# A change to a kernel

A Trainium2 kernel in Tile for eight cores. Each change is traced through the code before it is run; then its result is given, and at the end why.

## The inputs

The reference program's inputs, by name, type and shape, before any split over the cores:

~~~text
L0_attn_x: bfloat16 [8, 1024, 256]
L0_attn_W_kv_down: bfloat16 [256, 128]
L0_attn_W_k_up: bfloat16 [128, 256]
L0_attn_W_v_up: bfloat16 [128, 256]
L0_attn_W_q: bfloat16 [256, 256]
L0_attn_W_q_rope: bfloat16 [256, 32]
L0_attn_W_k_rope: bfloat16 [128, 32]
L0_attn_W_o: bfloat16 [256, 256]
L0_ffn_wqkv: bfloat16 [2, 256, 1536]
L0_ffn_q_scale: bfloat16 [2, 64]
L0_ffn_k_scale: bfloat16 [2, 64]
L0_ffn_wo: bfloat16 [2, 512, 256]
L0_ffn_ln_g: bfloat16 [2, 256]
L0_ffn_ln_b: bfloat16 [2, 256]
L0_ffn_w1: bfloat16 [2, 256, 1364]
L0_ffn_b1: bfloat16 [2, 1364]
L0_ffn_w2: bfloat16 [2, 682, 256]
L0_ffn_b2: bfloat16 [2, 256]
~~~

## The kernel

This version passes the check below.

~~~python
import math
from contextlib import ExitStack
import numpy as np
import ml_dtypes
from concourse import mybir
import concourse.bass as bass
from concourse.libnrt import logical_to_physical_core_id, get_dma_mask_from_physical, PhysicalAddress
BF = mybir.dt.bfloat16
F32 = mybir.dt.float32
I32 = mybir.dt.int32
A = mybir.ActivationFunctionType
O = mybir.AluOpType
AX = mybir.AxisListType
PSUM = bass.MemoryType.PSUM
NBLK, W, D = 8, 1024, 256
NC_ = 4
C = 256
HT = 114
HID = 682
LNS = 40
S1S = 1.0 / math.sqrt(48.0)
NEGBIG = -3.0e38
SAFE_BOUND = 60.0
LNSET = "natural_log_exp_and_others"
NOSYNC = mybir.DependencyInfo(mybir.DependencyClass.NoSync, mybir.DependencyReason.DATA)
def input_shard_spec():
    return {"L0_attn_x": (("core_a", "core_b", "hbm"), None, None)}
def _bf(a):
    return np.ascontiguousarray(a.astype(ml_dtypes.bfloat16))
CM_ID, CM_SH, CM_CA, CM_EB, CM_QE, CM_RE, CM_S4, CM_N = 0, 128, 256, 384, 512, 544, 576, 704
def _consts():
    t = np.arange(W, dtype=np.float64)
    inv = 1.0 / 10000.0 ** (np.arange(0, 32, 2) / 32.0)
    fr = np.outer(inv, t)
    c16, s16 = np.cos(fr), np.sin(fr)
    rope = np.stack([np.concatenate([c16] * 4, 0), np.concatenate([s16] * 4, 0)], 1)
    half = np.arange(0, 64, 2, dtype=np.float64)
    inv = 1.0 / 10000.0 ** (half / 64.0)
    fr = np.outer(inv, t)
    base = (half + 0.4 * 64) / (1.4 * 64)
    sc = base[:, None] ** ((t[None, :] - W // 2) / 64.0)
    c, s = np.cos(fr), np.sin(fr)
    xp = np.stack([c * sc, s * sc, c / sc, s / sc], 1)
    xp = np.concatenate([xp] * 4, 0)
    cm = np.zeros((128, CM_N), np.float64)
    cm[:, CM_ID:CM_ID + 128] = np.eye(128)
    cm[:, CM_SH:CM_SH + 128] = np.eye(128, k=1)
    cm[127, CM_CA] = 1.0
    for p in range(128):
        cm[p, CM_EB + 32 * (p // 32):CM_EB + 32 * (p // 32) + 32] = 1.0
    for t_ in range(2):
        for p in range(128):
            cm[p, CM_QE + 16 * t_ + 8 * t_ + p // 16] = 1.0
    cm[0:32, CM_RE:CM_RE + 16] = 1.0
    cm[32:64, CM_RE + 16:CM_RE + 32] = 1.0
    cm[0, CM_S4:CM_S4 + 128] = 1.0
    return _bf(rope), _bf(xp), _bf(cm)
class Act:
    def __init__(self, tc, sc):
        self.tc, self.sc = tc, sc
        self.reset()
    def reset(self):
        self.head, self.seg, self.pending = None, [], False
    def rec(self, r):
        ins = r.ins
        if self.pending and self.seg:
            for i in self.seg:
                self.tc.add_manual_dep(ins, i.name, NOSYNC, reason="act order")
            self.head, self.seg, self.pending = ins, [ins], False
        else:
            self.pending = False
            if self.head is not None:
                self.tc.add_manual_dep(ins, self.head.name, NOSYNC, reason="act order")
            self.seg.append(ins)
        return r
    def fence(self):
        self.pending = True
    def act(self, *a, **k):
        return self.rec(self.sc.activation(*a, **k))
    def copy(self, *a, **k):
        return self.sc.copy(*a, **k)
def kernel(tc, ins, outs):
    nc = tc.nc
    v, g, sc, pe, sy = nc.vector, nc.gpsimd, nc.scalar, nc.tensor, nc.sync
    act = Act(tc, sc)
    out = outs[0]
    pid = nc.partition_id()
    rope_np, xp_np, cm_np = _consts()
    rope_d = nc.inline_tensor(rope_np, name="rope_tab")
    xp_d = nc.inline_tensor(xp_np, name="xpos_tab")
    cm_d = nc.inline_tensor(cm_np, name="cmat")
    es = ExitStack()
    pool = lambda name, bufs, **k: es.enter_context(tc.tile_pool(name=name, bufs=bufs, **k))
    cst = pool("cst", 1)
    psS = pool("psS", 2, space=PSUM)
    psM = pool("psM", 4, space=PSUM)
    def mm(shape=(128, 512), dt=F32, nm="mm"):
        return psM.tile(list(shape), dt, name=nm, tag="mm")
    early = tc.tile_pool(name="early", bufs=1)
    ea = early.__enter__()
    X = cst.tile([128, NBLK, D], BF, name="X")
    xr = ins["L0_attn_x"][0].rearrange("(b p) d -> p b d", p=128)
    cm = cst.tile([128, CM_N], BF, name="cm")
    wkd = ea.tile([128, 2, 128], BF, name="wkd")
    wqr = ea.tile([128, 2, 64], BF, name="wqr")
    wkr = ea.tile([128, 64], BF, name="wkr")
    wq = ea.tile([128, 2, 256], BF, name="wq")
    wku = ea.tile([128, 256], BF, name="wku")
    rope = ea.tile([64, 2, W], BF, name="rope")
    wvu = ea.tile([128, 256], BF, name="wvu")
    qsr = ea.tile([1, 4, 64], BF, name="qsr")
    xp = cst.tile([128, 4, W], BF, name="xp")
    wo0 = cst.tile([128, 2, 256], BF, name="wo_s1")
    b1r = ea.tile([1, 2, 1364], BF, name="b1r")
    b2r = ea.tile([1, 2, 256], BF, name="b2r")
    lgb = ea.tile([4, 256], BF, name="lgb")
    wst, LW = [], [{}, {}]
    wkv_r = [ins["L0_ffn_wqkv"][l].rearrange("(k p) c -> p k c", p=128) for l in range(2)]
    sc.dma_start(out=cm[:], in_=cm_d[:, :])
    sy.dma_start(out=X[:, 0:4], in_=xr[:, 0:4])
    sy.dma_start(out=X[:, 4:8], in_=xr[:, 4:8])
    sc.dma_start(out=wkd[:], in_=ins["L0_attn_W_kv_down"].rearrange("(k p) c -> p k c", p=128))
    sy.dma_start(out=wqr[:, :, 0:32], in_=ins["L0_attn_W_q_rope"].rearrange("(k p) c -> p k c", p=128))
    sy.dma_start(out=wkr[:, 0:32], in_=ins["L0_attn_W_k_rope"][:, :])
    sy.dma_start(out=wku[:], in_=ins["L0_attn_W_k_up"][:, :])
    sy.dma_start(out=wq[:], in_=ins["L0_attn_W_q"].rearrange("(k p) c -> p k c", p=128))
    sy.dma_start(out=rope[:], in_=rope_d[:, :, :])
    sy.dma_start(out=qsr[:, 0:2].rearrange("p l d -> p (l d)"), in_=ins["L0_ffn_q_scale"].rearrange("l d -> (l d)").unsqueeze(0))
    sy.dma_start(out=qsr[:, 2:4].rearrange("p l d -> p (l d)"), in_=ins["L0_ffn_k_scale"].rearrange("l d -> (l d)").unsqueeze(0))
    sy.dma_start(out=xp[:], in_=xp_d[:, :, :])
    sy.dma_start(out=wvu[:], in_=ins["L0_attn_W_v_up"][:, :])
    for l in range(2):
        wst.append(ea.tile([128, 2, 1024], BF, name=f"wst{l}"))
        sy.dma_start(out=wst[l][:], in_=wkv_r[l][:, :, 0:1024])
    sy.dma_start(out=b1r[:].rearrange("p l c -> p (l c)"), in_=ins["L0_ffn_b1"].rearrange("l c -> (l c)").unsqueeze(0))
    sy.dma_start(out=b2r[:].rearrange("p l c -> p (l c)"), in_=ins["L0_ffn_b2"].rearrange("l c -> (l c)").unsqueeze(0))
    sy.dma_start(out=lgb[0:2], in_=ins["L0_ffn_ln_g"][:, :])
    sy.dma_start(out=lgb[2:4], in_=ins["L0_ffn_ln_b"][:, :])
    sy.dma_start(out=wo0[:], in_=ins["L0_attn_W_o"].rearrange("(k p) c -> p k c", p=128))
    for l in range(2):
        d = LW[l]
        d["wv"] = cst.tile([128, 2, 512], BF, name=f"wv{l}")
        sy.dma_start(out=d["wv"][:], in_=wkv_r[l][:, :, 1024:1536])
        d["wo"] = cst.tile([128, 4, 256], BF, name=f"wo{l}")
        sy.dma_start(out=d["wo"][:], in_=ins["L0_ffn_wo"][l].rearrange("(k p) c -> p k c", p=128))
        d["w1"] = cst.tile([128, 2, 1364], BF, name=f"w1{l}")
        sy.dma_start(out=d["w1"][:], in_=ins["L0_ffn_w1"][l].rearrange("(k p) c -> p k c", p=128))
        d["w2"] = cst.tile([HT, 6, 256], BF, name=f"w2{l}")
        sy.dma_start(out=d["w2"][:, 0:5], in_=ins["L0_ffn_w2"][l, 0:5 * HT].rearrange("(k p) c -> p k c", p=HT))
        sy.dma_start(out=d["w2"][0:HID - 5 * HT, 5], in_=ins["L0_ffn_w2"][l, 5 * HT:HID])
    ident = cm[:, CM_ID:CM_ID + 128]
    warm = psS.tile([128, 2, 512], F32, name="warm", tag="S")
    for i in range(14):
        pe.matmul(warm[:, i % 2], lhsT=ident, rhs=cm[:, 0:512], start=True, stop=True)
    act.rec(sc.preload_act_table_set(LNSET))
    epst = cst.tile([128, 3], F32, name="epst")
    g.memset(epst[:, 0:1], 1e-5)
    g.memset(epst[:, 1:2], 0.5 * LNS * math.log(2.0))
    g.memset(epst[:, 2:3], 1e-35)
    ones = cst.tile([1, 256], BF, name="ones")
    g.memset(ones[:], 1.0)
    wqp = cst.tile([128, 2, 4, 128], BF, name="wqp")
    wkp = cst.tile([128, 4, 2, 128], BF, name="wkp")
    g.memset(wqp[:], 0.0)
    g.memset(wkp[:], 0.0)
    va = cst.tile([128, NBLK, 16, 17], BF, name="va")
    g.memset(va[:, :, :, 16:17], 1.0)
    v.tensor_scalar_mul(wqr[:, :, 32:48], wqr[:, :, 16:32], -1.0)
    v.tensor_copy(wqr[:, :, 48:64], wqr[:, :, 0:16])
    v.tensor_scalar_mul(wkr[:, 32:48], wkr[:, 16:32], -1.0)
    v.tensor_copy(wkr[:, 48:64], wkr[:, 0:16])
    def ln_rstd(p, mv, nb, nm):
        r = p.tile([128, nb], F32, name=f"rs{nm}", tag=f"rs{nm}")
        act.act(r[:], mv, A.Ln, bias=epst[:, 0:1])
        act.act(r[:], r[:], A.Exp, scale=-0.5)
        return r
    qsx = ea.tile([1, 4, 2, 4, 32], BF, name="qsx")
    for a in range(4):
        g.tensor_copy(qsx[:, a], qsr[:, a].rearrange("p (h d) -> p h d", h=2).unsqueeze(2).to_broadcast((1, 2, 4, 32)))
    QS = []
    for l in range(2):
        p = mm((128, 4), F32, "prep")
        for qk in range(2):
            for hf in range(2):
                pe.matmul(p[:, 2 * qk + hf:2 * qk + hf + 1],
                          lhsT=qsx[:, 2 * qk + l, hf].rearrange("p r d -> p (r d)"),
                          rhs=ones[:, 0:1], start=True, stop=True)
        qs = cst.tile([128, 8], F32, name=f"qs{l}")
        v.tensor_copy(qs[:, 0:4], p[:])
        v.tensor_scalar_mul(qs[:, 4:8], p[:], -1.0)
        QS.append(qs)
    xT = cst.tile([128, 2, W], BF, name="xT")
    ckv = cst.tile([128, W], BF, name="ckv")
    rp = cst.tile([64, W], BF, name="rp")
    mx = ea.tile([32, 2], F32, name="mx")
    mxk = ea.tile([32, 2], F32, name="mxk")
    for hf4 in range(2):
        cs = slice(512 * hf4, 512 * hf4 + 512)
        st = ea.tile([128, 4, 6], F32, name="st", tag=f"st{hf4}")
        mv = ea.tile([128, 4, 2], F32, name="mv", tag=f"mv{hf4}")
        for b in range(4):
            v.bn_stats(st[:, b], X[:, 4 * hf4 + b])
            v.bn_aggr(mv[:, b], st[:, b])
        r = ln_rstd(ea, mv[:, :, 1], 4, f"a{hf4}")
        xn = ea.tile([128, 4, D], BF, name="xn", tag=f"xn{hf4}")
        p = mm((128, 2, 512), BF, "tp")
        for b in range(4):
            v.tensor_scalar(xn[:, b], X[:, 4 * hf4 + b], mv[:, b, 0:1], r[:, b:b + 1], O.subtract, O.mult)
            for k in range(2):
                pe.transpose(p[:, k, b * 128:(b + 1) * 128], xn[:, b, k * 128:(k + 1) * 128], ident)
        v.tensor_copy(xT[:, :, cs], p[:])
        p = mm()
        for k in range(2):
            pe.matmul(p[:], lhsT=wkd[:, k], rhs=xT[:, k, cs], start=k == 0, stop=k == 1)
        act.copy(ckv[:, cs], p[:])
        rr = psS.tile([128, 2, 512], F32, name="rr", tag="S")
        for hf in range(2):
            for k in range(2):
                pe.matmul(rr[0:32, hf], lhsT=wqr[:, k, 32 * hf:32 * hf + 32], rhs=xT[:, k, cs], start=k == 0, stop=k == 1)
            pe.matmul(rr[32:64, hf], lhsT=wkr[:, 32 * hf:32 * hf + 32], rhs=ckv[:, cs], start=True, stop=True)
        t12 = ea.tile([64, 2, 512], BF, name="t12", tag=f"t12{hf4}")
        v.tensor_mul(t12[:], rr[0:64], rope[:, :, cs])
        v.tensor_add(rp[:, cs], t12[:, 0], t12[:, 1])
        sq = ea.tile([128, 5, 512], BF, name="sq", tag=f"sq{hf4}")
        g.tensor_mul(sq[0:64, 4], rp[:, cs], rp[:, cs])
        for t in range(2):
            p = mm()
            pe.matmul(p[:], lhsT=wku[:, t * 128:(t + 1) * 128], rhs=ckv[:, cs], start=True, stop=True)
            act.act(sq[:, 2 + t], p[:], A.Square)
            p = mm()
            for k in range(2):
                pe.matmul(p[:], lhsT=wq[:, k, t * 128:(t + 1) * 128], rhs=xT[:, k, cs], start=k == 0, stop=k == 1)
            act.act(sq[:, t], p[:], A.Square)
        for i, m_ in ((0, mx), (1, mxk)):
            p = mm((32, 512), F32, "ssq")
            for t in range(2):
                pe.matmul(p[0:16], lhsT=cm[:, CM_QE + 16 * t:CM_QE + 16 * t + 16], rhs=sq[:, 2 * i + t], start=t == 0, stop=False)
            pe.matmul(p[0:16], lhsT=cm[0:64, CM_RE + 16 * i:CM_RE + 16 * i + 16], rhs=sq[0:64, 4], start=False, stop=True)
            v.tensor_reduce(m_[0:16, hf4:hf4 + 1], p[0:16], AX.X, O.max)
    mxb = ea.tile([16, 2], BF, name="mxb")
    v.tensor_tensor(mxb[:, 0:1], mx[0:16, 0:1], mx[0:16, 1:2], O.max)
    v.tensor_tensor(mxb[:, 1:2], mxk[0:16, 0:1], mxk[0:16, 1:2], O.max)
    p = mm((1, 2, 16), F32, "fl")
    for i in range(2):
        pe.matmul(p[:, i], lhsT=mxb[:, i:i + 1], rhs=ident[0:16, 0:16], start=True, stop=True)
    fr = ea.tile([1, 64], F32, name="fr")
    v.tensor_copy(fr[:, 0:32], p[:].rearrange("p a b -> p (a b)"))
    v.tensor_mul(fr[:, 32:48], fr[:, 0:16], fr[:, 16:32])
    v.tensor_reduce(fr[:, 48:49], fr[:, 32:48], AX.X, O.max)
    v.tensor_scalar_mul(fr[:, 48:49], fr[:, 48:49], (S1S / SAFE_BOUND) ** 2)
    qs2 = ea.tile([1, 4, 64], F32, name="qs2")
    g.tensor_mul(qs2[:], qsr[:], qsr[:])
    v.tensor_reduce(fr[:, 49:53], qs2[:], AX.X, O.max)
    v.tensor_mul(fr[:, 53:55], fr[:, 49:51], fr[:, 51:53])
    v.tensor_scalar_mul(fr[:, 53:55], fr[:, 53:55], (8.0 / SAFE_BOUND) ** 2)
    v.tensor_reduce(fr[:, 55:56], fr[:, 53:55], AX.X, O.max)
    v.tensor_tensor(fr[:, 56:57], fr[:, 55:56], fr[:, 48:49], O.max)
    flag = cst.tile([1, 1], I32, name="flag")
    v.tensor_scalar(flag[:], fr[:, 56:57], 1.0, None, O.is_gt)
    for b in range(0, NBLK, 2):
        p = mm((128, 2, 256))
        for i in range(2):
            pe.matmul(p[:, i], lhsT=ckv[:, (b + i) * 128:(b + i + 1) * 128], rhs=wvu[:], start=True, stop=True)
        v.tensor_copy(va[:, b:b + 2, :, 0:16], p[:].rearrange("p b (h d) -> p b h d", d=16))
    for e in range(2):
        for k in range(2):
            v.tensor_copy(wqp[:, k, :, 64 * e:64 * e + 32], wq[:, k].rearrange("p (t e d) -> p e t d", e=2, d=32)[:, e])
        for m in range(2):
            v.tensor_copy(wkp[:, :, m, 64 * e + 16 * m:64 * e + 16 * m + 16],
                          wku[:].rearrange("p (t e m d) -> p e m t d", e=2, m=2, d=16)[:, e, m])
    for l in range(2):
        d = LW[l]
        d["wp"] = cst.tile([128, 2, 2, 2, 2, 128], BF, name=f"wp{l}")
        for k in range(2):
            for qk in range(2):
                for gr in range(2):
                    c0 = qk * 512 + gr * 256
                    v.tensor_copy(d["wp"][:, k, qk, gr].rearrange("p a (h x) -> p a h x", x=32),
                                  wst[l][:, k, c0:c0 + 256].rearrange("p (h a x) -> p a h x", a=2, x=32))
        p = mm((128, 12), F32, "prep")
        b1 = cst.tile([128, 12], F32, name=f"b1{l}")
        for m in range(12):
            c0 = (m // 6) * HID + (m % 6) * HT
            sz = HT if m % 6 < 5 else HID - 5 * HT
            pe.matmul(p[0:sz, m:m + 1], lhsT=b1r[:, l, c0:c0 + sz], rhs=ones[:, 0:1], start=True, stop=True)
        for m0 in (0, 6):
            z = HID - 5 * HT
            v.tensor_copy(b1[0:HT, m0:m0 + 5], p[0:HT, m0:m0 + 5])
            v.tensor_copy(b1[0:z, m0 + 5:m0 + 6], p[0:z, m0 + 5:m0 + 6])
        d["b1"] = b1
    p = mm((128, 2, 4), BF, "prep")
    for k in range(2):
        pe.transpose(p[:, k], lgb[:, k * 128:(k + 1) * 128], ident[0:4, 0:4])
    gb = cst.tile([128, 2, 4], F32, name="gb")
    v.tensor_copy(gb[:], p[:])
    p = mm((128, 2, 256), F32, "prep")
    pe.matmul(p[:].rearrange("p a b -> p (a b)"), lhsT=ones[:, 0:128], rhs=b2r[:].rearrange("p l c -> p (l c)"), start=True, stop=True)
    b2b = cst.tile([128, 2, 256], BF, name="b2b")
    act.copy(b2b[:], p[:])
    early.__exit__(None, None, None)
    ka = cst.tile([128, 4, 2, W], BF, name="ka")
    Y = cst.tile([128, NBLK, D], BF, name="Y")
    X1 = X
    wk = pool("wk", 1, reuse_waits="tile")
    w2p = pool("w2p", 2, reuse_waits="tile")
    w3p = pool("w3p", 4, reuse_waits="tile")
    pp1 = pool("pp1", 10, reuse_waits="tile")
    pp2 = pool("pp2", 6, reuse_waits="tile")
    land = nc.dram_tensor("land", [2, 8, 128, 4 * D], BF)
    CH = [{}, {}]
    safe = [False]
    DONE = set()
    QA = {}
    QB = [cst.tile([128, 4, 2, C], BF, name=f"qb{i}") for i in range(2)]
    for i in range(2):
        g.memset(QB[i][0:64, :, 1], 0.0)
        g.memset(QB[i][64:128, :, 0], 0.0)
    def s1q(c):
        cs = slice(C * c, C * c + C)
        qa = QB[c % 2]
        QA[c] = qa
        for t0 in (0, 2):
            p = mm((128, 2, C), F32, "pq")
            for i in range(2):
                for k in range(2):
                    pe.matmul(p[:, i], lhsT=wqp[:, k, t0 + i], rhs=xT[:, k, cs], start=k == 0, stop=k == 1)
            act.copy(qa[0:64, t0:t0 + 2, 0], p[0:64])
            v.tensor_copy(qa[64:128, t0:t0 + 2, 1], p[64:128])
            yield
        for t0 in range(4):
            p = mm((128, 2, C), F32, "pk")
            for i in range(2):
                pe.matmul(p[:, i], lhsT=wkp[:, t0, i], rhs=ckv[:, cs], start=True, stop=True)
            if t0 % 2:
                act.copy(ka[:, t0, :, cs], p[:])
            else:
                v.tensor_copy(ka[:, t0, :, cs], p[:])
            yield
        for e in range(2):
            sy.dma_start(out=qa[64 * e + 32:64 * e + 64, :, e], in_=rp[0:32, cs].unsqueeze(1).to_broadcast((32, 4, C)))
            sy.dma_start(out=ka[64 * e + 32:64 * e + 64].rearrange("p t m n -> p (t m) n")[:, :, cs],
                         in_=rp[32:64, cs].unsqueeze(1).to_broadcast((32, 8, C)))
        yield
    def neg_rows(M):
        nm = w2p.tile([128, 2, 4], BF, name="nm", tag="nm")
        v.tensor_scalar_mul(nm[:], M[:], -1.0)
        NM = wk.tile([128, 4, C], BF, name="NM", tag="lnt")
        v.memset(NM[:], 0.0)
        for h in range(4):
            p = mm((1, 2, 128), BF, "nt")
            for qb in range(2):
                pe.transpose(p[:, qb], nm[:, qb, h:h + 1], ident)
            v.tensor_copy(NM[0:1, h], p[:].rearrange("p a b -> p (a b)"))
        return NM
    def s1_max(c, T):
        M = w2p.tile([128, 2, 4], F32, name="M1", tag="M1")
        for qb in range(2):
            n = (2 * c + qb + 1) * 128
            for e in range(2):
                for m in range(2):
                    s = psS.tile([128, 1024], F32, name="sm", tag="S")
                    for o0 in range(0, n, 512):
                        w_ = min(512, n - o0)
                        pe.matmul(s[:, o0:o0 + w_], lhsT=QA[c][64 * e:64 * e + 64, T, e, qb * 128:qb * 128 + 128],
                                  rhs=ka[64 * e:64 * e + 64, T, m, o0:o0 + w_], start=True, stop=True)
                    t_ = pp1.tile([128, 1024], BF, name="smt", tag="pt")
                    act.copy(t_[:, 0:n], s[:, 0:n])
                    g.affine_select(out=t_[:, n - 128:n], in_=t_[:, n - 128:n], pattern=[[-1, 128]], compare_op=O.is_ge,
                                    fill=NEGBIG, base=0, channel_multiplier=1)
                    v.tensor_reduce(M[:, qb, 2 * e + m:2 * e + m + 1], t_[:, 0:n], AX.X, O.max)
        return neg_rows(M)
    def loc_max(gr, qT, kT, prev):
        M = w2p.tile([128, 2, 4], F32, name="M1", tag="M1")
        for qb in range(2):
            js = [(kT, qb, 1)]
            if qb == 1:
                js.insert(0, (kT, 0, 0))
            elif prev:
                js.insert(0, (prev[0], 1, 0))
            n = 128 * len(js)
            for h in range(4):
                r0 = 32 * h
                s = psS.tile([128, 1024], F32, name="sm", tag="S")
                for i, (kt, kb, _) in enumerate(js):
                    for hf in range(2):
                        pe.matmul(s[:, 128 * i:128 * i + 128], lhsT=qT[r0:r0 + 32, gr, hf, qb * 128:qb * 128 + 128],
                                  rhs=kt[r0:r0 + 32, gr, hf, kb * 128:kb * 128 + 128], start=hf == 0, stop=hf == 1,
                                  tile_position=(r0, 0))
                t_ = pp1.tile([128, 1024], BF, name="smt", tag="pt")
                act.copy(t_[:, 0:n], s[:, 0:n])
                for i, (_, _, cur) in enumerate(js):
                    sg = -1 if cur else 1
                    ap = t_[:, 128 * i:128 * i + 128]
                    g.affine_select(out=ap, in_=ap, pattern=[[sg, 128]], compare_op=O.is_ge, fill=NEGBIG, base=0,
                                    channel_multiplier=-sg)
                v.tensor_reduce(M[:, qb, h:h + 1], t_[:, 0:n], AX.X, O.max)
        return neg_rows(M)
    s4 = cm[:, CM_S4:CM_S4 + 128]
    def s1(c):
        qa = QA[c]
        ob = wk.tile([128, 2, 256], BF, name="ob", tag="ob")
        def scores(T, m, NM):
            P = []
            for t in range(c, -1, -1):
                s = psS.tile([128, 2, 512], F32, name="s1", tag="S")
                pt = pp1.tile([128, 2, 512], BF, name="pt", tag="pt")
                for i in range(2):
                    kb = 2 * t + i
                    q0 = 128 if (t == c and i == 1) else 0
                    o_ = s[:, i].rearrange("p (e n) -> p e n", e=2)[:, :, q0:C]
                    pe.matmul(o_, lhsT=ka[:, T, m, kb * 128:(kb + 1) * 128], rhs=qa[:, T, :, q0:C], start=True, stop=NM is None)
                    if NM is not None:
                        for e in range(2):
                            pe.matmul(s[:, i, C * e + q0:C * e + C], lhsT=s4, rhs=NM[:, 2 * e + m, q0:C], start=False, stop=True)
                if t < c:
                    act.act(pt[:], s[:], A.Exp, scale=S1S)
                else:
                    act.act(pt[:, 0], s[:, 0], A.Exp, scale=S1S)
                    pv1 = pt[:, 1].rearrange("p (e n) -> p e n", e=2)[:, :, 128:C]
                    act.act(pv1, s[:, 1].rearrange("p (e n) -> p e n", e=2)[:, :, 128:C], A.Exp, scale=S1S)
                    for i in range(2):
                        ap = pt[:, i].rearrange("p (e n) -> p e n", e=2)[:, :, 128 * i:128 * i + 128]
                        g.affine_select(out=ap, in_=ap, pattern=[[0, 2], [1, 128]],
                                        compare_op=O.is_ge, fill=0.0, base=0, channel_multiplier=-1)
                P.insert(0, pt)
                yield
            return P
        def pv(T, m, P):
            o = mm((128, 2, 2, 17), F32, "o1")
            for qb in range(2):
                nk = 2 * c + qb + 1
                order = list(range(nk)) if c else list(range(nk - 1, -1, -1))
                for e in range(2):
                    for n_, kb in enumerate(order):
                        col = C * e + 128 * qb
                        pe.matmul(o[:, qb, e], lhsT=P[kb // 2][:, kb % 2, col:col + 128],
                                  rhs=va[:, kb, 4 * T + 2 * e + m], start=n_ == 0, stop=n_ == nk - 1)
            rc = w2p.tile([128, 2, 2], F32, name="rc", tag="rc")
            v.reciprocal(rc[:], o[:, :, :, 16])
            v.tensor_mul(ob[:, :, 64 * T:64 * T + 64].rearrange("p b (e m d) -> p b e m d", e=2, d=16)[:, :, :, m], o[:, :, :, 0:16],
                         rc[:].unsqueeze(3).to_broadcast((128, 2, 2, 16)))
        todo = None
        for T in range(4):
            NM = s1_max(c, T) if safe[0] else None
            for m in range(2):
                P = yield from scores(T, m, NM)
                if todo:
                    pv(*todo)
                todo = (T, m, P)
                yield
        pv(*todo)
        yield
        p = mm((128, 2, C), BF, "tp")
        for b in range(2):
            for k in range(2):
                pe.transpose(p[:, k, b * 128:(b + 1) * 128], ob[:, b, k * 128:(k + 1) * 128], ident)
        oT = wk.tile([128, 2, C], BF, name="oT1", tag="oT1")
        v.tensor_copy(oT[:], p[:])
        p = mm((128, 2, 256))
        for b in range(2):
            for k in range(2):
                pe.matmul(p[:, b], lhsT=oT[:, k, b * 128:(b + 1) * 128], rhs=wo0[:, k], start=k == 0, stop=k == 1)
        b0 = 2 * c
        v.tensor_add(X1[:, b0:b0 + 2], p[:], X[:, b0:b0 + 2])
        st = w2p.tile([128, 2, 6], F32, name="st1", tag="st1")
        mv = w2p.tile([128, 2, 2], F32, name="mv1", tag="mv1")
        for b in range(2):
            v.bn_stats(st[:, b], X1[:, b0 + b])
            v.bn_aggr(mv[:, b], st[:, b])
        r = ln_rstd(w2p, mv[:, :, 1], 2, "b")
        for b in range(2):
            v.tensor_scalar(Y[:, b0 + b], X1[:, b0 + b], mv[:, b, 0:1], r[:, b:b + 1], O.subtract, O.mult)
        DONE.add((0, c))
        yield
    def attn(l, c):
        while (l, c) not in DONE or (c > 0 and (l, c - 1, "kv") not in DONE):
            yield
        d = LW[l]
        cs = slice(C * c, C * c + C)
        b0 = 2 * c
        xs = w2p.tile([128, 2 * C + 1], BF, name="xs", tag=f"xs{l}")
        if c == 0:
            g.memset(xs[:, C:C + 1], 0.0)
        else:
            g.tensor_copy(xs[:, C:C + 1], CH[l]["xs"][:, 2 * C:2 * C + 1])
        CH[l]["xs"] = xs
        p = mm((128, 2, C), BF, "tp")
        for b in range(2):
            for k in range(2):
                pe.transpose(p[:, k, b * 128:(b + 1) * 128], Y[:, b0 + b, k * 128:(k + 1) * 128], ident)
        act.copy(xs[:, 0:C], p[:, 0])
        act.copy(xs[:, C + 1:2 * C + 1], p[:, 1])
        hT = [xs[:, 0:C], xs[:, C:2 * C]]
        raw = w2p.tile([128, 2, 2, 2, C], BF, name="raw", tag="raw")
        TB = []
        for qk in range(2):
            T = w3p.tile([128, 2, 2, C], BF, name="tb", tag="tb")
            q_ = QS[l]
            v.tensor_scalar_mul(T[:, :, 0], xp[:, 2 * qk:2 * qk + 2, cs], q_[:, 2 * qk:2 * qk + 1])
            v.tensor_scalar_mul(T[:, 0, 1], xp[:, 2 * qk, cs], q_[:, 2 * qk + 1:2 * qk + 2])
            v.tensor_scalar_mul(T[:, 1, 1], xp[:, 2 * qk + 1, cs], q_[:, 2 * qk + 5:2 * qk + 6])
            TB.append(T)
        rb = w2p.tile([128, 2, 2, C], BF, name="rb", tag="rb")
        sqs = []
        for qk in range(2):
            for gr in range(2):
                p = mm((128, 2, C), F32, "pr")
                for hf in range(2):
                    for k in range(2):
                        pe.matmul(p[:, hf], lhsT=d["wp"][:, k, qk, gr, hf], rhs=hT[k], start=k == 0, stop=k == 1)
                if gr == 0:
                    act.copy(raw[:, qk, gr], p[:])
                else:
                    v.tensor_copy(raw[:, qk, gr], p[:])
                sq = w3p.tile([128, 2, C], BF, name="sq", tag="sq")
                g.tensor_mul(sq[:], raw[:, qk, gr], raw[:, qk, gr])
                sqs.append(sq)
                yield "proj" if qk == 1 and gr == 0 else None
        for qk in range(2):
            ss = mm((128, 2, C), F32, "ss")
            for gr in (1, 0):
                for hf in range(2):
                    pe.matmul(ss[:, gr], lhsT=cm[:, CM_EB:CM_EB + 128], rhs=sqs[2 * qk + gr][:, hf], start=hf == 0, stop=hf == 1)
            lnt = wk.tile([128, 2, C], F32, name="lnt", tag="lnt")
            act.act(lnt[:], ss[:], A.Ln, scale=float(2.0 ** LNS), bias=epst[:, 2:3])
            act.act(rb[:, qk], lnt[:], A.Exp, scale=-0.5, bias=epst[:, 1:2])
            v.tensor_scalar_min(rb[:, qk], rb[:, qk], 1e12)
            yield
        vt = w2p.tile([128, 2, 8, 65], BF, name="vt", tag=f"vt{l}")
        g.memset(vt[:, :, :, 64:65], 1.0)
        for b in range(2):
            p = mm()
            for k in range(2):
                pe.matmul(p[:], lhsT=hT[k][:, b * 128:(b + 1) * 128], rhs=d["wv"][:, k], start=k == 0, stop=k == 1)
            act.copy(vt[:, b, :, 0:64], p[:].rearrange("p (h d) -> p h d", d=64))
        yield
        qT = w2p.tile([128, 2, 2, C], BF, name="qT", tag="qT")
        kT = w2p.tile([128, 2, 2, C], BF, name="kT", tag=f"kT{l}")
        for qk, dst in ((0, qT), (1, kT)):
            rw = raw[:, qk]
            v.tensor_mul(rw, rw, rb[:, qk].unsqueeze(2).to_broadcast((128, 2, 2, C)))
            aa = wk.tile([128, 2, 2, C], BF, name="aa", tag="aa")
            T = TB[qk]
            v.tensor_mul(aa[:], rw, T[:, 0].unsqueeze(1).to_broadcast((128, 2, 2, C)))
            v.tensor_mul(rw, rw, T[:, 1].unsqueeze(1).to_broadcast((128, 2, 2, C)))
            for hf in range(2):
                v.tensor_add(dst[:, :, hf], aa[:, :, hf], rw[:, :, 1 - hf])
            yield
        assert c == 0 or (l, c - 1, "kv") in DONE
        prev = CH[l].get("prev")
        CH[l]["prev"] = (kT, vt)
        DONE.add((l, c, "kv"))
        on = wk.tile([128, 2, 512], BF, name="on", tag=f"on{l}")
        PT = []
        for gr in range(2):
            pts = []
            PT.append(pts)
            S = [psS.tile([128, 2, 512], F32, name="s2", tag="S") for _ in range(2)]
            jobs = [(kT, 0, 128, 0, 256), (kT, 128, 384, 128, 128)]
            if prev:
                jobs.insert(0, (prev[0], 128, 0, 0, 128))
            NM = loc_max(gr, qT, kT, prev) if safe[0] else None
            for kt, k0, o0, q0, n in jobs:
                for hf in range(2):
                    for pe_ in range(4):
                        r0 = 32 * pe_
                        lm = pe.matmul(S[pe_ // 2][:, pe_ % 2, o0:o0 + n], lhsT=kt[r0:r0 + 32, gr, hf, k0:k0 + 128],
                                  rhs=qT[r0:r0 + 32, gr, hf, q0:q0 + n], start=hf == 0, stop=hf == 1 and NM is None,
                                  tile_position=(r0, 0))
                if NM is not None:
                    for h in range(4):
                        lm = pe.matmul(S[h // 2][:, h % 2, o0:o0 + n], lhsT=s4, rhs=NM[:, h, q0:q0 + n], start=False, stop=True)
            for pr in range(2):
                s = S[pr]
                pt = pp2.tile([128, 2, 512], BF, name="pt2", tag="pt2")
                z = 0 if prev else 128
                act.act(pt[:, :, z:512], s[:, :, z:512], A.Exp, scale=8.0)
                pv = pt[:].rearrange("p e (i s n) -> p e i s n", s=2, n=128)
                ap = pv[:, :, :, 1]
                g.affine_select(out=ap, in_=ap, pattern=[[0, 2], [0, 2], [1, 128]], compare_op=O.is_ge, fill=0.0,
                                base=0, channel_multiplier=-1)
                if prev:
                    ap = pv[:, :, :, 0]
                    g.affine_select(out=ap, in_=ap, pattern=[[0, 2], [0, 2], [-1, 128]], compare_op=O.is_ge, fill=0.0,
                                    base=0, channel_multiplier=1)
                else:
                    ap = pv[:, :, 1, 0]
                    g.affine_select(out=ap, in_=ap, pattern=[[0, 2], [-1, 128]], compare_op=O.is_ge, fill=0.0,
                                    base=0, channel_multiplier=1)
                pts.append(pt)
            yield
        for gr in range(2):
            pts = PT[gr]
            for qb in range(2):
                o = mm((128, 4, 65), F32, "o2")
                for h in range(4):
                    pt = pts[h // 2][:, h % 2]
                    js = [(256 * qb + 128, vt[:, qb])]
                    if qb == 1:
                        js.insert(0, (256, vt[:, 0]))
                    elif prev:
                        js.insert(0, (0, prev[1][:, 1]))
                    for n_, (o0, vv) in enumerate(js):
                        om = pe.matmul(o[:, h], lhsT=pt[:, o0:o0 + 128], rhs=vv[:, 4 * gr + h], start=n_ == 0, stop=n_ == len(js) - 1)
                        if gr == 0 and qb == 0 and h == 0 and n_ == 0:
                            tc.add_manual_dep(om.ins, lm.ins.name, NOSYNC, reason="pe order")
                rc = w2p.tile([128, 4], F32, name="rc2", tag="rc2")
                v.reciprocal(rc[:], o[:, :, 64])
                v.tensor_mul(on[:, qb, 256 * gr:256 * gr + 256].rearrange("p (h d) -> p h d", d=64), o[:, :, 0:64],
                             rc[:].unsqueeze(2).to_broadcast((128, 4, 64)))
            yield
        oT = wk.tile([128, 4, C], BF, name="oT2", tag="oT2")
        p = mm((128, 4, C), BF, "tp")
        for b in range(2):
            for k in range(4):
                pe.transpose(p[:, k, b * 128:(b + 1) * 128], on[:, b, k * 128:(k + 1) * 128], ident)
        v.tensor_copy(oT[:], p[:])
        p = mm((128, 2, 256))
        for b in range(2):
            for k in range(4):
                pe.matmul(p[:, b], lhsT=oT[:, k, b * 128:(b + 1) * 128], rhs=d["wo"][:, k], start=k == 0, stop=k == 3)
        v.tensor_add(Y[:, b0:b0 + 2], p[:], Y[:, b0:b0 + 2])
        yield
        sh = mm((128, 2, 128), F32, "sh")
        for b in range(2):
            if b == 1:
                pb = Y[:, b0, 128:256]
            else:
                pb = CH[l].get("last")
            pe.matmul(sh[:, b], lhsT=cm[:, CM_SH:CM_SH + 128], rhs=Y[:, b0 + b, 128:256], start=True, stop=pb is None)
            if pb is not None:
                pe.matmul(sh[:, b], lhsT=cm[:, CM_CA:CM_CA + 128], rhs=pb, start=False, stop=True)
        if c < NC_ - 1:
            last = w2p.tile([128, 128], BF, name="last", tag=f"last{l}")
            g.tensor_copy(last[:], Y[:, b0 + 1, 128:256])
            CH[l]["last"] = last[:]
        st = w2p.tile([128, 2, 2, 6], F32, name="stf", tag="stf")
        mv = w2p.tile([128, 2, 2], F32, name="mvf", tag="mvf")
        for b in range(2):
            v.bn_stats(st[:, b, 0], Y[:, b0 + b, 0:128])
            v.bn_stats(st[:, b, 1], sh[:, b])
            v.bn_aggr(mv[:, b], st[:, b].rearrange("p a s -> p (a s)"))
        r = ln_rstd(w2p, mv[:, :, 1], 2, "f")
        xn = w2p.tile([128, 2, D], BF, name="xn2", tag="xn2")
        for b in range(2):
            v.tensor_scalar(xn[:, b, 0:128], Y[:, b0 + b, 0:128], mv[:, b, 0:1], r[:, b:b + 1], O.subtract, O.mult)
            v.tensor_scalar(xn[:, b, 128:256], sh[:, b], mv[:, b, 0:1], r[:, b:b + 1], O.subtract, O.mult)
        hT2 = w2p.tile([128, 2, C], BF, name="hT2", tag=f"hT2{l}")
        p = mm((128, 2, C), BF, "tp")
        for b in range(2):
            for k in range(2):
                pe.transpose(p[:, k, b * 128:(b + 1) * 128], xn[:, b, k * 128:(k + 1) * 128], ident)
        for k in range(2):
            v.tensor_scalar(hT2[:, k], p[:, k], gb[:, k, l:l + 1], gb[:, k, 2 + l:3 + l], O.mult, O.add)
        CH[l]["hT", c] = hT2
        res = w2p.tile([128, 2, 256], BF, name="res", tag=f"res{l}")
        g.tensor_add(res[:], Y[:, b0:b0 + 2], b2b[:, l].unsqueeze(1).to_broadcast((128, 2, 256)))
        if l == 1:
            g.tensor_add(res[:], res[:], X1[:, b0:b0 + 2])
        CH[l]["res", c] = res[:]
        yield
    def ffn1(l, c):
        d = LW[l]
        hT2 = CH[l]["hT", c]
        u = w2p.tile([128, 6, C], BF, name="u", tag=f"u")
        for m in range(6):
            sz = HT if m < 5 else HID - 5 * HT
            p = mm((128, 2, C), F32, "pf")
            for ag in (1, 0):
                c0 = ag * HID + m * HT
                for k in range(2):
                    pe.matmul(p[0:sz, ag], lhsT=d["w1"][:, k, c0:c0 + sz], rhs=hT2[:, k], start=k == 0, stop=k == 1)
            gl = w2p.tile([128, C], BF, name="gl", tag="gl")
            act.act(gl[0:sz], p[0:sz, 1], A.Gelu, bias=d["b1"][0:sz, 6 + m:7 + m])
            v.scalar_tensor_tensor(u[0:sz, m], p[0:sz, 0], d["b1"][0:sz, m:m + 1], gl[0:sz], O.add, O.mult)
            yield
        CH[l]["u", c] = u
    def ffn2(l, c):
        d = LW[l]
        b0 = 2 * c
        u = CH[l]["u", c]
        p = mm((128, 2, 256))
        for b in range(2):
            for m in range(6):
                sz = HT if m < 5 else HID - 5 * HT
                pe.matmul(p[:, b], lhsT=u[0:sz, m, b * 128:(b + 1) * 128], rhs=d["w2"][0:sz, m], start=m == 0, stop=m == 5)
        v.tensor_add((Y if l == 0 else X1)[:, b0:b0 + 2], p[:], CH[l]["res", c])
        DONE.add((l + 1, c))
        yield
    def run(*gens):
        gens = [x for x in gens if x is not None]
        while gens:
            for x in list(gens):
                if next(x, "end") == "end":
                    gens.remove(x)
    def w(gen, k=1):
        while True:
            for _ in range(k):
                if next(gen, "end") == "end":
                    return
            yield
    def par(*gens):
        gens = list(gens)
        while gens:
            for x in list(gens):
                if next(x, "end") == "end":
                    gens.remove(x)
            yield
    def chain(*gens):
        for x in gens:
            yield from x
    def gelus(*gens):
        act.fence()
        run(*gens)
        act.fence()
        act.rec(sc.preload_act_table_set(LNSET))
    def until(gen, mark):
        while True:
            x = next(gen, "end")
            if x in (mark, "end"):
                return
            yield
    def take(gen, n):
        for _ in range(n):
            if next(gen, "end") == "end":
                return
            yield
    def send(cc, ci):
        for arm in tc.SwitchCoreId([mybir.EngineType.Pool]):
            r = arm.logical % 8
            me = logical_to_physical_core_id(arm.logical, arm.node_id_4)
            if r == 0:
                if ci == 0:
                    cc.wait_entry_barrier(synchronizes=[land[:, :, :, :]])
            else:
                dst = logical_to_physical_core_id(arm.logical - r, arm.node_id_4)
                pa = PhysicalAddress.from_phys(dst, node_id=arm.node_id_4)
                cc.remote_dma(land[ci, r], X1[:, 4 * ci:4 * ci + 4].rearrange("p b d -> p (b d)"), remote_sem=cc.sems[ci],
                              pid=pa.pnc, routing_id=pa.rid, dma_engine_mask=get_dma_mask_from_physical(me, dst))
    def recv(cc):
        for arm in tc.SwitchCoreId([mybir.EngineType.Pool]):
            r = arm.logical % 8
            me = logical_to_physical_core_id(arm.logical, arm.node_id_4)
            if r == 0:
                for ci in range(2):
                    tot = sum(bin(get_dma_mask_from_physical(logical_to_physical_core_id(arm.logical + q, arm.node_id_4), me)).count("1")
                              for q in range(1, 8))
                    cc.wait_inc(cc.sems[ci], tot, acquire=[land[ci]])
    with es:
        cc = es.enter_context(tc.collective(replica_groups=[list(range(8))], shared_outs=[land[:, :, :, :]], sems=2))
        unsafe = nc.values_load(flag[0:1, 0:1], min_val=0, max_val=1)
        with tc.If(unsafe > 0) as cond:
            act.reset()
            act.rec(sc.preload_act_table_set(LNSET))
            safe[0] = True
            for c in range(NC_):
                run(s1q(c))
                run(s1(c))
            for l in range(2):
                for c in range(NC_):
                    run(attn(l, c))
                    gelus(ffn1(l, c))
                    run(ffn2(l, c))
            send(cc, 0)
            send(cc, 1)
        with cond.Else():
            act.reset()
            act.rec(sc.preload_act_table_set(LNSET))
            safe[0] = False
            CH[0].clear()
            DONE.clear()
            CH[1].clear()
            run(s1q(0))
            run(s1(0), s1q(1))
            def group(gen):
                act.fence()
                run(gen)
                act.fence()
                act.rec(sc.preload_act_table_set(LNSET))
            run(w(s1(1), 2), attn(0, 0), s1q(2))
            run(attn(0, 1), w(s1(2), 2), s1q(3))
            p02, p10 = attn(0, 2), attn(1, 0)
            def g1():
                yield from par(ffn1(0, 0), until(p02, "proj"))
                yield from ffn2(0, 0)
                yield from par(ffn1(0, 1))
                yield from ffn2(0, 1)
            group(g1())
            run(w(s1(3), 2), chain(p10, attn(1, 1)), chain(p02, attn(0, 3)))
            p12 = attn(1, 2)
            def g2():
                yield from par(ffn1(0, 2))
                yield from ffn2(0, 2)
                yield from par(ffn1(0, 3))
                yield from ffn2(0, 3)
                yield from par(ffn1(1, 0))
                yield from ffn2(1, 0)
                yield from par(ffn1(1, 1), until(p12, "proj"))
                yield from ffn2(1, 1)
            group(g2())
            send(cc, 0)
            run(p12, attn(1, 3))
            def g3():
                yield from ffn1(1, 2)
                yield from ffn2(1, 2)
                yield from ffn1(1, 3)
                yield from ffn2(1, 3)
            group(g3())
            send(cc, 1)
        act.reset()
        recv(cc)
        with tc.If(pid == 0):
            for ci in range(2):
                for r in range(8):
                    src = X1[:, 4 * ci:4 * ci + 4] if r == 0 else land[ci, r].rearrange("p (b d) -> p b d", d=D)
                    (sy if r % 2 else sc).dma_start(out=out[r, ci * 512:ci * 512 + 512].rearrange("(b p) d -> p b d", p=128), in_=src)
~~~

## The check

Each version is built for the chip and then run in the instruction-level simulator with its race detector on. The run must end, and the outputs must be finite and agree with the reference within bounds. A version can fail by a data race, a semaphore race, a deadlock, NaN or inf, wrong values, a read of memory that it has not written, or a refusal by the build. The simulator fills memory that was never written with NaN and refuses most reads of bytes that still belong to an earlier tile. Tile gives a tile its slot at its first write; tiles of one tag take their slots in the order in which the code first writes them, while other ready work may be reordered; a deadlock over slots is found when the kernel is built.

## Change 1, to the kernel above

~~~diff
--- before.py
+++ after.py
@@ -303,6 +303,7 @@
     X1 = X
     wk = pool("wk", 1, reuse_waits="tile")
     w2p = pool("w2p", 2, reuse_waits="tile")
+    r3p = pool("r3p", 3, reuse_waits="tile")
     w3p = pool("w3p", 4, reuse_waits="tile")
     pp1 = pool("pp1", 10, reuse_waits="tile")
     pp2 = pool("pp2", 6, reuse_waits="tile")
@@ -317,6 +318,8 @@
         g.memset(QB[i][64:128, :, 0], 0.0)
     def s1q(c):
         cs = slice(C * c, C * c + C)
+        while c > 1 and ("s1", c - 2) not in DONE:
+            yield
         qa = QB[c % 2]
         QA[c] = qa
         for t0 in (0, 2):
@@ -340,6 +343,7 @@
             sy.dma_start(out=qa[64 * e + 32:64 * e + 64, :, e], in_=rp[0:32, cs].unsqueeze(1).to_broadcast((32, 4, C)))
             sy.dma_start(out=ka[64 * e + 32:64 * e + 64].rearrange("p t m n -> p (t m) n")[:, :, cs],
                          in_=rp[32:64, cs].unsqueeze(1).to_broadcast((32, 8, C)))
+        DONE.add(("q", c))
         yield
     def neg_rows(M):
         nm = w2p.tile([128, 2, 4], BF, name="nm", tag="nm")
@@ -397,6 +401,8 @@
         return neg_rows(M)
     s4 = cm[:, CM_S4:CM_S4 + 128]
     def s1(c):
+        while ("q", c) not in DONE:
+            yield
         qa = QA[c]
         ob = wk.tile([128, 2, 256], BF, name="ob", tag="ob")
         def scores(T, m, NM):
@@ -471,9 +477,10 @@
         for b in range(2):
             v.tensor_scalar(Y[:, b0 + b], X1[:, b0 + b], mv[:, b, 0:1], r[:, b:b + 1], O.subtract, O.mult)
         DONE.add((0, c))
+        DONE.add(("s1", c))
         yield
     def attn(l, c):
-        while (l, c) not in DONE or (c > 0 and (l, c - 1, "kv") not in DONE):
+        while (l, c) not in DONE or (c > 0 and (l, c - 1, "xs") not in DONE):
             yield
         d = LW[l]
         cs = slice(C * c, C * c + C)
@@ -484,6 +491,7 @@
         else:
             g.tensor_copy(xs[:, C:C + 1], CH[l]["xs"][:, 2 * C:2 * C + 1])
         CH[l]["xs"] = xs
+        DONE.add((l, c, "xs"))
         p = mm((128, 2, C), BF, "tp")
         for b in range(2):
             for k in range(2):
@@ -491,10 +499,10 @@
         act.copy(xs[:, 0:C], p[:, 0])
         act.copy(xs[:, C + 1:2 * C + 1], p[:, 1])
         hT = [xs[:, 0:C], xs[:, C:2 * C]]
-        raw = w2p.tile([128, 2, 2, 2, C], BF, name="raw", tag="raw")
+        raw = r3p.tile([128, 2, 2, 2, C], BF, name="raw", tag="raw")
         TB = []
         for qk in range(2):
-            T = w3p.tile([128, 2, 2, C], BF, name="tb", tag="tb")
+            T = r3p.tile([128, 2, 2, C], BF, name="tb", tag="tb")
             q_ = QS[l]
             v.tensor_scalar_mul(T[:, :, 0], xp[:, 2 * qk:2 * qk + 2, cs], q_[:, 2 * qk:2 * qk + 1])
             v.tensor_scalar_mul(T[:, 0, 1], xp[:, 2 * qk, cs], q_[:, 2 * qk + 1:2 * qk + 2])
@@ -546,7 +554,8 @@
             for hf in range(2):
                 v.tensor_add(dst[:, :, hf], aa[:, :, hf], rw[:, :, 1 - hf])
             yield
-        assert c == 0 or (l, c - 1, "kv") in DONE
+        while c > 0 and (l, c - 1, "kv") not in DONE:
+            yield
         prev = CH[l].get("prev")
         CH[l]["prev"] = (kT, vt)
         DONE.add((l, c, "kv"))
@@ -621,6 +630,8 @@
                 pe.matmul(p[:, b], lhsT=oT[:, k, b * 128:(b + 1) * 128], rhs=d["wo"][:, k], start=k == 0, stop=k == 3)
         v.tensor_add(Y[:, b0:b0 + 2], p[:], Y[:, b0:b0 + 2])
         yield
+        while c > 0 and (l, c - 1, "last") not in DONE:
+            yield
         sh = mm((128, 2, 128), F32, "sh")
         for b in range(2):
             if b == 1:
@@ -634,6 +645,7 @@
             last = w2p.tile([128, 128], BF, name="last", tag=f"last{l}")
             g.tensor_copy(last[:], Y[:, b0 + 1, 128:256])
             CH[l]["last"] = last[:]
+            DONE.add((l, c, "last"))
         st = w2p.tile([128, 2, 2, 6], F32, name="stf", tag="stf")
         mv = w2p.tile([128, 2, 2], F32, name="mvf", tag="mvf")
         for b in range(2):
@@ -777,8 +789,7 @@
                 run(gen)
                 act.fence()
                 act.rec(sc.preload_act_table_set(LNSET))
-            run(w(s1(1), 2), attn(0, 0), s1q(2))
-            run(attn(0, 1), w(s1(2), 2), s1q(3))
+            run(w(chain(s1(1), s1(2)), 2), attn(0, 0), attn(0, 1), chain(s1q(2), s1q(3)))
             p02, p10 = attn(0, 2), attn(1, 0)
             def g1():
                 yield from par(ffn1(0, 0), until(p02, "proj"))
@@ -786,7 +797,7 @@
                 yield from par(ffn1(0, 1))
                 yield from ffn2(0, 1)
             group(g1())
-            run(w(s1(3), 2), chain(p10, attn(1, 1)), chain(p02, attn(0, 3)))
+            run(w(s1(3), 2), p10, p02, attn(1, 1), attn(0, 3))
             p12 = attn(1, 2)
             def g2():
                 yield from par(ffn1(0, 2))
~~~

### Trace

**Step 1: the diff, hunk by hunk.**
- New pool `r3p`, 3 buffers per tag, in SBUF.
- `s1q` spins until `("s1", c-2)` is in DONE, then uses `QB[c % 2]`.
- `s1q` adds `("q", c)` at its end.
- `s1` spins on `("q", c)`.
- `s1` adds `("s1", c)`.
- `attn`'s entry now waits for `(l, c-1, "xs")` instead of `"kv"`. `"xs"` is added just after the halo column copy.
- `raw` goes from w2p (2 slots) to r3p (3). `tb` goes from w3p (4) to r3p (3).
- The assert on `"kv"` becomes a yield loop.
- A loop on `(l, c-1, "last")` stands before `sh`, and `"last"` is added when `c < 3`.
- The first two `run` calls merge into one, with `chain(s1(1), s1(2))` and `chain(s1q(2), s1q(3))`.
- The third becomes `run(w(s1(3), 2), p10, p02, attn(1, 1), attn(0, 3))`, so p10 and attn(1,1) are no longer chained.

**Step 2: can the Python spin for ever?** In the safe branch, `s1q(c)` and `s1(c)` run one after the other, so `("s1", c-2)` and `("q", c)` exist when asked for. There attn(l,c) follows attn(l,c-1) in full, so `"xs"`, `"kv"` and `"last"` exist too. In Else, `DONE.clear()` empties the set, then `run(s1q(0))` and `run(s1(0), s1q(1))` supply `("q",0)`, `("q",1)` and `("s1",0)`. `s1q(2)` needs `("s1",0)`, which is there. `s1q(3)` needs `("s1",1)`, added by the first element of the chain. No endless spin.

**Step 3: QB reuse.** Does `s1q(3)` overwrite `QB[1]` while s1(1) is still reading it? It starts only after `DONE.add(("s1", c))` for c = 1, so all those reads come earlier in the code and Tile orders the later write after them. `QA[c]` is set before `("q", c)`. Closed.

**Step 4: first merged run.** s1(1) yields 8 × 3 + 2 = 26 times, two per round, so `(0,1)` appears in round 13. attn(0,0) takes one yield per round: 4 proj, 2 ss, 1 vt, 2 rope, 2 score, 2 PV make 13, so by round 13 it has emitted both PV groups. attn(0,1) thus begins almost a whole generator later. `on0`, `raw` and `tb` see little overlap here. No trouble found.

**Step 5: who runs together in the third run.** g1 has run `ffn2(0,0)` and `ffn2(0,1)`, so `(1,0)` and `(1,1)` are in DONE. In round 1 p10 starts and adds `(1,0,"xs")`. attn(1,1), called p11 here, stands later in the list, so its entry test passes in that same round. Both now step in lockstep:
- r1–r4 proj, r5–r6 ss, r7 vt, r8–r9 rope
- r10–r11 scores gr 0 and 1
- r12 PV gr 0, r13 PV gr 1
- r14 transposes of `on`

The loop on `"kv"` does not separate them: p10 adds `(1,0,"kv")` in r10 before p11 gets its turn. p02 was advanced through three projections in g1 and is ahead; its PV falls in r9–r10.

**Step 6: tb and raw.** tb first writes run p02 q, p02 k, p10 q, p10 k, p11 q, p11 k over 3 slots. p10 k waits for p02's rope q (r5), p11 q for p02's rope k (r6), p11 k for p10's rope q (r8). Does any of these need a later tb? p02's ropes need its own rb, `aa`, qT and kT0, none of them held by p10 or p11. p10's rope q needs only p10's own tb q. The order resolves. raw holds p02, p10 and p11 in 3 slots.

**Step 7: sq, lnt, rb.** sq has 4 slots. After p02's are freed, p10 q0, p11 q0, p10 q1 and p11 q1 fill them; p10's ss for q reads just q0 and q1 and frees two. The ss PSUM tile waits only for `pr` tiles, which are drained into raw. rb's third tile (p11) waits for p02's rope k, which does not depend on p11. No cycle.

**Step 8: `on1`.** The tile is `on = wk.tile([128, 2, 512], BF, name="on", tag=f"on{l}")`, and `wk` has 1 buffer. For l = 1, p10 and p11 share the one slot `on1`. p10 first writes it in r12 by `v.tensor_mul(on[:, qb, ...], o[:, :, 0:64], rc...)`. It stays taken until p10's `pe.transpose(p[:, k, ...], on[:, b, ...], ident)`, emitted in r14, has read both column halves, gr 0 and gr 1. p11's first `tensor_mul` into `on`, emitted in r12, must wait for that release.

**Step 9: what p11 holds meanwhile.** `rc = w2p.tile([128, 4], F32, name="rc2", tag="rc2")` has 2 slots. First-write order of rc2 in the code:
- r12: p10 gr 0 qb 0, qb 1; then p11 gr 0 qb 0, qb 1
- r13: p10 gr 1 qb 0, qb 1; then p11 gr 1

p10's gr 0 pair is released by its own multiplies. p11's gr 0 pair then takes both slots through `v.reciprocal`, and each is released only by p11's multiply into `on1`. p10's gr 1 `v.reciprocal` is next in the order and finds no slot. Cycle: p10 gr 1 rc2 → p11's gr 0 multiplies → `on1` slot → p10's transposes → p10's gr 1 multiplies → p10 gr 1 rc2.

**Step 10: can reordering escape it?** Tiles of one tag are first written in code order, so p10's gr 1 rc2 cannot pass p11's gr 0 pair. p11's multiply cannot take `on1` while p10's tile is unreleased, since there is one buffer. The PSUM tag agrees: `mm` has 4 slots, p11's four `o2` tiles (r12, r13) come before p10's r14 `tp`, and all four drain only into `on1`. That is a second cycle by itself. p02 uses `on0` and offers no relief. The former `chain(p10, attn(1, 1))` kept p11's PV behind p10's transposes.

**Step 11: remaining places.** The `"last"` loop comes after the PV stage and is met in order: p10 adds its mark before p11 reads it. g2 and g3 are unchanged. r3p adds one 4 KiB raw slot per partition and removes one 2 KiB tb slot, a small growth.

**Step 12: forecast.** QB, DONE, tb, sq and rb close. The single `on1` slot with two layer-1 attention chunks in lockstep gives a slot cycle on every schedule. The build's slot allocation should stop there, before any simulation: a deadlock.

Verdict before the run: it deadlocks (chance of passing: 4 in 100).

### Result

The version deadlocked.

~~~text
concourse.bass_interp.DeadlockException: Deadlock detected!
Tile vt_13431 (needed by I-13432, InstMemset from kernel.py::538) is waiting for a slot of tag 'vt1' of pool 'w2p' (bufs=2); all of that tag's slots are held by vt_11376, vt_11421.
Tile tb_12765 (needed by I-12766, InstTensorScalarPtr from kernel.py::507) is waiting for a slot of tag 'tb' (without tag= or offset=, a tile's tag is its name) of pool 'r3p' (bufs=3); all of that tag's slots are held by tb_12301, tb_12305, tb_12761.
Tile on_11659 (needed by I-11862, InstTensorTensor from kernel.py::618) is waiting for a slot of tag 'on1' of pool 'wk' (bufs=1); all of that tag's slots are held by on_11608.
Tile rc2_11922 (needed by I-11923, InstReciprocal from kernel.py::617) is waiting for a slot of tag 'rc2' (without tag= or offset=, a tile's tag is its name) of pool 'w2p' (bufs=2); all of that tag's slots are held by rc2_11860, rc2_11872.
Tile o2_11937 (needed by I-11938, InstMatmult from kernel.py::613) is waiting for a slot of tag 'mm' of pool 'psM' (bufs=4); all of that tag's slots are held by o2_11851, o2_11863, o2_11917, o2_11925.
Tile pt_12133 (needed by I-12136, InstActivation from kernel.py::79) is waiting for a slot of tag 'pt' (without tag= or offset=, a tile's tag is its name) of pool 'pp1' (bufs=10); all of that tag's slots are held by pt_11695, pt_11703, pt_11789, pt_11794, pt_11910, pt_11962, pt_11967, pt_12014, pt_12120, pt_12128.
Tile s1_12176 (needed by I-12178, InstMatmult from kernel.py::417) is waiting for a slot of tag 'S' of pool 'psS' (bufs=2); all of that tag's slots are held by s1_12132, s1_12137.
If the tiles on a line above must be live at the same time, raise bufs= for their tag or give some of them another tag.
Core 0, ins I-11924, InstTensorTensor from kernel.py::618 deadlocked waiting for instruction I-11923, InstReciprocal from kernel.py::617 to complete in instruction I-11924
[cut]
~~~

## Trying a fix

Steps 8 to 10 found this fault. `on_11659` is p11's, refused by p10's `on_11608`; `rc2_11860` and `rc2_11872` are p11's, blocking p10's `rc2_11922`; `o2_11937` is p11's next. A repair must emit p11's PV behind p10's transposes; a gate costs no SBUF. The message is cut.

~~~diff
--- before.py
+++ after.py
@@ -599,4 +599,6 @@
                 pts.append(pt)
             yield
+        while c > 0 and (l, c - 1, "on") not in DONE:
+            yield
         for gr in range(2):
             pts = PT[gr]
@@ -624,4 +626,5 @@
             for k in range(4):
                 pe.transpose(p[:, k, b * 128:(b + 1) * 128], on[:, b, k * 128:(k + 1) * 128], ident)
+        DONE.add((l, c, "on"))
         v.tensor_copy(oT[:], p[:])
         p = mm((128, 2, 256))
~~~

p10 marks `on` in r14, so p11 runs its PV in r14 and r15, behind every reader of p10's tile; rc2 and mm then drain in code order. Until then p11 keeps its pt2 tiles: eight tiles of p10 and p11 meet six slots, but p10's gr 0 PV frees two and needs none of p11's gr 1 pt2 tiles. The added loop ends, since p10's generator never waits for p11's. SBUF does not grow. What remains is a fault hidden in later runs. Chance of passing: 86 in 100.

The patched version passed the check.

The run confirms that the gate cures the fault for the check; the patched version was not run on a chip. "A repair must emit p11's PV behind p10's transposes" is too strong: a second buffer for `on` would also let p11's multiplies run, at a cost in SBUF. The gate keeps the merged `run` calls but gives up overlap of p11's PV with p10's, two rounds of emission.

## Why change 1 failed

The rule, from the message and the check's own statement, is that a tile waits at its first write until its tag has a free slot, and that tiles of one tag are first written in code order. A slot tied up behind a tag with no free slot can therefore block the very chunk that must free that tag, as `rc2` does here behind the one-buffer `on1`.

Before the change, `chain(p10, attn(1, 1))` protected the single `on1` buffer: the second chunk did not start until the first had emitted its transposes.

On a chip. The build stops while the instructions are being ordered, so no program exists and nothing reaches a chip.

The trace in hindsight. Steps 8 to 10 decided it, and their cycle through `on1` and `rc2` holds.

Step 7 is false in "waits only for `pr` tiles". Tag `mm` is shared, and by the trace's rounds the four tiles before p10's first ss in r5 are p02's two vt tiles, attn(1,1)'s `pr` and s1(3)'s `o1`. Its account of sq is also out of order: p10 stands ahead of p02 in the `run` list, so p10's q0 takes the fourth sq slot in r1 before p02's fourth sq tile, which then waits for p02's own ss for q. That ss reads only p02's q0 and q1, so the step's conclusion survives both slips.

Step 10's second cycle, through `mm`, was not reached in that form. The message shows attn(1,1)'s two gr 0 tiles and p10's two gr 1 tiles holding the four slots. The patched version does not have that cycle, because attn(1,1)'s `o2` tiles now follow p10's r14 `tp` in the code.

The patched version keeps the rounds up to the PV stage, so the tb, sq, rb and QB doubts are settled as closed.

To carry over. When two generators that ran one after the other are made to interleave, list every tag both write with its buffer count. Look for a tag whose slots, one or several, can all be held by the first generator, and whose release needs a slot of another tag that the second generator takes first and can free only after that release.
